# Work schedule rewritten as explicit tables with one entry kind per engine step, and the engines' dispatch loops adapted to it

A Trainium2 kernel in raw Bass, reviewed for correctness before it was run.

## The reference

~~~python
import numpy as np
import jax
import jax.numpy as jnp
def _softmax(x, axis=-1):
    return jax.nn.softmax(x, axis=axis)
def _gelu(x):
    return jax.nn.gelu(x, approximate=True)
def _silu(x):
    return jax.nn.silu(x)
def _sigmoid(x):
    return jax.nn.sigmoid(x)
def _layernorm(x, axis=-1, eps=1e-05):
    m = jnp.mean(x, axis=axis, keepdims=True)
    v = jnp.var(x, axis=axis, keepdims=True)
    return (x - m) / jnp.sqrt(v + eps)
def _scatter_add(tgt, idx, src, axis=0):
    return tgt.at[idx].add(src)
def _segment_sum(src, seg, n):
    return jax.ops.segment_sum(src, seg, n)
kernel_name = 'mk_seq_postln_d1_jaxref_r8_398a40'
def setup_inputs(seed: int=0):
    np.random.seed(seed)
    _w = jnp.asarray
    def _L0_attn_setup():
        import jax, jax.numpy as jnp
        import numpy as np
        D_MODEL = 128
        N_HEADS = 16
        LATENT_HEADS = 8
        LATENT_DIM = 64
        N_LATENTS = 64
        WINDOW = 32
        HEAD_DIM = D_MODEL // N_HEADS
        LAT_HD = LATENT_DIM // LATENT_HEADS
        B, S = (2, 512)
        def _pool_to_latents(x):
            Bx, Sx, C = x.shape
            chunk = max(1, Sx // N_LATENTS)
            return x.reshape(Bx, N_LATENTS, chunk, C).mean(axis=2)
        def _local_window_attn(Q, K, V):
            Bx, H, Sx, D = Q.shape
            W = WINDOW
            nb = Sx // W
            Qb = Q.reshape(Bx, H, nb, W, D)
            Kp = jnp.pad(K, ((0, 0), (0, 0), (W, 0), (0, 0))).reshape(Bx, H, nb + 1, W, D)
            Vp = jnp.pad(V, ((0, 0), (0, 0), (W, 0), (0, 0))).reshape(Bx, H, nb + 1, W, D)
            Kw = jnp.concatenate([Kp[:, :, :-1], Kp[:, :, 1:]], axis=3)
            Vw = jnp.concatenate([Vp[:, :, :-1], Vp[:, :, 1:]], axis=3)
            i = jnp.arange(W)[:, None]
            j = jnp.arange(2 * W)[None, :]
            base = (j > i) & (j <= i + W)
            blk0 = (jnp.arange(nb) > 0)[:, None, None] | (j >= W)[None, :, :]
            mask = base[None, :, :] & blk0
            sc = jnp.einsum('bhnid,bhnjd->bhnij', Qb, Kw) / np.sqrt(D).astype(np.float32)
            sc = jnp.where(mask[None, None], sc, -jnp.inf)
            p = jax.nn.softmax(sc, axis=-1)
            out = jnp.einsum('bhnij,bhnjd->bhnid', p, Vw)
            return out.reshape(Bx, H, Sx, D)
        key = jax.random.key(seed)
        ks = jax.random.split(key, 11)
        std = 0.02
        w = lambda k, shp: jax.random.normal(k, shp, jnp.float32) * std
        return {'x': jax.random.normal(ks[0], (B, S, D_MODEL), jnp.float32), 'wq': w(ks[1], (D_MODEL, D_MODEL)), 'wk': w(ks[2], (D_MODEL, D_MODEL)), 'wv': w(ks[3], (D_MODEL, D_MODEL)), 'wgq': w(ks[4], (D_MODEL, LATENT_DIM)), 'wgk': w(ks[5], (D_MODEL, LATENT_DIM)), 'wgv': w(ks[6], (D_MODEL, LATENT_DIM)), 'r_out_w': w(ks[7], (LATENT_DIM, D_MODEL)), 'gate_local_w': w(ks[8], (N_HEADS, HEAD_DIM)), 'gate_remote_w': w(ks[9], (N_HEADS, HEAD_DIM)), 'w_out': w(ks[10], (D_MODEL, D_MODEL))}
    _L0_attn_in = _L0_attn_setup()
    def _L0_ffn_setup():
        import jax, jax.numpy as jnp
        import numpy as np
        D_IN, D_HID = (128, 512)
        def _ternary(key, shape):
            return jax.random.randint(key, shape, -1, 2).astype(jnp.float32)
        def _tlin(x, w, s):
            return jnp.einsum('bsi,oi->bso', x, w) * s
        key = jax.random.key(seed)
        ks = jax.random.split(key, 12)
        inv = lambda fan: 1.0 / np.sqrt(fan).astype(np.float32)
        return {'x': jax.random.normal(ks[0], (4, 256, D_IN), dtype=jnp.float32), 'w1_w': _ternary(ks[1], (D_HID, D_IN)), 'w1_s': jax.random.uniform(ks[2], (D_HID,), dtype=jnp.float32) * inv(D_IN), 'w2_w': _ternary(ks[3], (D_HID, D_IN)), 'w2_s': jax.random.uniform(ks[4], (D_HID,), dtype=jnp.float32) * inv(D_IN), 'h1_w': _ternary(ks[5], (D_HID, D_HID)), 'h1_s': jax.random.uniform(ks[6], (D_HID,), dtype=jnp.float32) * inv(D_HID), 'h2_w': _ternary(ks[7], (D_HID, D_HID)), 'h2_s': jax.random.uniform(ks[8], (D_HID,), dtype=jnp.float32) * inv(D_HID), 'w3_w': _ternary(ks[9], (D_IN, D_HID)), 'w3_s': jax.random.uniform(ks[10], (D_IN,), dtype=jnp.float32) * inv(D_HID)}
    _L0_ffn_in = _L0_ffn_setup()
    _d = {'L0_attn_x': _L0_attn_in['x'], 'L0_attn_wq': _L0_attn_in['wq'], 'L0_attn_wk': _L0_attn_in['wk'], 'L0_attn_wv': _L0_attn_in['wv'], 'L0_attn_wgq': _L0_attn_in['wgq'], 'L0_attn_wgk': _L0_attn_in['wgk'], 'L0_attn_wgv': _L0_attn_in['wgv'], 'L0_attn_r_out_w': _L0_attn_in['r_out_w'], 'L0_attn_gate_local_w': _L0_attn_in['gate_local_w'], 'L0_attn_gate_remote_w': _L0_attn_in['gate_remote_w'], 'L0_attn_w_out': _L0_attn_in['w_out'], 'L0_ffn_w1_w': _L0_ffn_in['w1_w'], 'L0_ffn_w1_s': _L0_ffn_in['w1_s'], 'L0_ffn_w2_w': _L0_ffn_in['w2_w'], 'L0_ffn_w2_s': _L0_ffn_in['w2_s'], 'L0_ffn_h1_w': _L0_ffn_in['h1_w'], 'L0_ffn_h1_s': _L0_ffn_in['h1_s'], 'L0_ffn_h2_w': _L0_ffn_in['h2_w'], 'L0_ffn_h2_s': _L0_ffn_in['h2_s'], 'L0_ffn_w3_w': _L0_ffn_in['w3_w'], 'L0_ffn_w3_s': _L0_ffn_in['w3_s']}
    _x0 = _d['L0_attn_x']
    _d['L0_attn_x'] = jax.random.normal(jax.random.fold_in(jax.random.key(seed), 1), (2, 1024, 128), dtype=_x0.dtype)
    del _x0
    return _d
def reference(L0_attn_x, L0_attn_wq, L0_attn_wk, L0_attn_wv, L0_attn_wgq, L0_attn_wgk, L0_attn_wgv, L0_attn_r_out_w, L0_attn_gate_local_w, L0_attn_gate_remote_w, L0_attn_w_out, L0_ffn_w1_w, L0_ffn_w1_s, L0_ffn_w2_w, L0_ffn_w2_s, L0_ffn_h1_w, L0_ffn_h1_s, L0_ffn_h2_w, L0_ffn_h2_s, L0_ffn_w3_w, L0_ffn_w3_s):
    def _L0_attn_ref(x, wq, wk, wv, wgq, wgk, wgv, r_out_w, gate_local_w, gate_remote_w, w_out):
        import jax, jax.numpy as jnp
        import numpy as np
        D_MODEL = 128
        N_HEADS = 16
        LATENT_HEADS = 8
        LATENT_DIM = 64
        N_LATENTS = 64
        WINDOW = 32
        HEAD_DIM = D_MODEL // N_HEADS
        LAT_HD = LATENT_DIM // LATENT_HEADS
        B, S = (2, 512)
        def _pool_to_latents(x):
            Bx, Sx, C = x.shape
            chunk = max(1, Sx // N_LATENTS)
            return x.reshape(Bx, N_LATENTS, chunk, C).mean(axis=2)
        def _local_window_attn(Q, K, V):
            Bx, H, Sx, D = Q.shape
            W = WINDOW
            nb = Sx // W
            Qb = Q.reshape(Bx, H, nb, W, D)
            Kp = jnp.pad(K, ((0, 0), (0, 0), (W, 0), (0, 0))).reshape(Bx, H, nb + 1, W, D)
            Vp = jnp.pad(V, ((0, 0), (0, 0), (W, 0), (0, 0))).reshape(Bx, H, nb + 1, W, D)
            Kw = jnp.concatenate([Kp[:, :, :-1], Kp[:, :, 1:]], axis=3)
            Vw = jnp.concatenate([Vp[:, :, :-1], Vp[:, :, 1:]], axis=3)
            i = jnp.arange(W)[:, None]
            j = jnp.arange(2 * W)[None, :]
            base = (j > i) & (j <= i + W)
            blk0 = (jnp.arange(nb) > 0)[:, None, None] | (j >= W)[None, :, :]
            mask = base[None, :, :] & blk0
            sc = jnp.einsum('bhnid,bhnjd->bhnij', Qb, Kw) / np.sqrt(D).astype(np.float32)
            sc = jnp.where(mask[None, None], sc, -jnp.inf)
            p = jax.nn.softmax(sc, axis=-1)
            out = jnp.einsum('bhnij,bhnjd->bhnid', p, Vw)
            return out.reshape(Bx, H, Sx, D)
        Bx, Sx, _ = x.shape
        chunk = max(1, Sx // N_LATENTS)
        Q = (x @ wq).reshape(Bx, Sx, N_HEADS, HEAD_DIM).transpose(0, 2, 1, 3)
        K = (x @ wk).reshape(Bx, Sx, N_HEADS, HEAD_DIM).transpose(0, 2, 1, 3)
        V = (x @ wv).reshape(Bx, Sx, N_HEADS, HEAD_DIM).transpose(0, 2, 1, 3)
        local = _local_window_attn(Q, K, V)
        GQ = (x @ wgq).reshape(Bx, Sx, LATENT_HEADS, LAT_HD).transpose(0, 2, 1, 3)
        GK = _pool_to_latents(x @ wgk).reshape(Bx, N_LATENTS, LATENT_HEADS, LAT_HD).transpose(0, 2, 1, 3)
        GV = _pool_to_latents(x @ wgv).reshape(Bx, N_LATENTS, LATENT_HEADS, LAT_HD).transpose(0, 2, 1, 3)
        lsc = jnp.einsum('bhsd,bhnd->bhsn', GQ, GK) / np.sqrt(LAT_HD).astype(np.float32)
        lmask = jnp.arange(N_LATENTS)[None, :] <= (jnp.arange(Sx) // chunk)[:, None]
        lsc = jnp.where(lmask[None, None], lsc, -jnp.inf)
        lp = jax.nn.softmax(lsc, axis=-1)
        rem = jnp.einsum('bhsn,bhnd->bhsd', lp, GV)
        rem = rem.transpose(0, 2, 1, 3).reshape(Bx, Sx, LATENT_DIM) @ r_out_w
        rem = rem.reshape(Bx, Sx, N_HEADS, HEAD_DIM).transpose(0, 2, 1, 3)
        gl = jax.nn.sigmoid(jnp.einsum('bhsd,hd->bhs', Q, gate_local_w))[..., None]
        gr = jax.nn.sigmoid(jnp.einsum('bhsd,hd->bhs', Q, gate_remote_w))[..., None]
        out = gl * local + gr * rem
        out = out.transpose(0, 2, 1, 3).reshape(Bx, Sx, D_MODEL)
        return out @ w_out
    def _L0_ffn_ref(x, w1_w, w1_s, w2_w, w2_s, h1_w, h1_s, h2_w, h2_s, w3_w, w3_s):
        import jax, jax.numpy as jnp
        import numpy as np
        D_IN, D_HID = (128, 512)
        def _ternary(key, shape):
            return jax.random.randint(key, shape, -1, 2).astype(jnp.float32)
        def _tlin(x, w, s):
            return jnp.einsum('bsi,oi->bso', x, w) * s
        h = jax.nn.silu(_tlin(x, w1_w, w1_s)) * _tlin(x, w2_w, w2_s)
        h = jax.nn.gelu(_tlin(h, h1_w, h1_s), approximate=False)
        h = jax.nn.gelu(_tlin(h, h2_w, h2_s), approximate=False)
        return _tlin(h, w3_w, w3_s)
    x = L0_attn_x
    x = _layernorm(x + _L0_attn_ref(x, L0_attn_wq, L0_attn_wk, L0_attn_wv, L0_attn_wgq, L0_attn_wgk, L0_attn_wgv, L0_attn_r_out_w, L0_attn_gate_local_w, L0_attn_gate_remote_w, L0_attn_w_out), axis=-1)
    x = _layernorm(x + _L0_ffn_ref(x, L0_ffn_w1_w, L0_ffn_w1_s, L0_ffn_w2_w, L0_ffn_w2_s, L0_ffn_h1_w, L0_ffn_h1_s, L0_ffn_h2_w, L0_ffn_h2_s, L0_ffn_w3_w, L0_ffn_w3_s), axis=-1)
    return x
_drawn_inputs = setup_inputs
def setup_inputs(seed=0):
    import zlib
    import numpy as np
    out = dict(_drawn_inputs(seed))
    spreads = {}
    factors = {'L0_attn_wq': 8.0,
     'L0_attn_wk': 8.0,
     'L0_attn_wv': 8.0,
     'L0_attn_wgq': 8.0,
     'L0_attn_wgk': 8.0,
     'L0_attn_wgv': 8.0,
     'L0_attn_r_out_w': 8.0,
     'L0_attn_gate_local_w': 8.0,
     'L0_attn_gate_remote_w': 8.0,
     'L0_attn_w_out': 8.0,
     'L0_ffn_w1_w': 8.0,
     'L0_ffn_w1_s': 8.0,
     'L0_ffn_w2_w': 8.0,
     'L0_ffn_w2_s': 8.0,
     'L0_ffn_h1_w': 8.0,
     'L0_ffn_h1_s': 8.0,
     'L0_ffn_h2_w': 8.0,
     'L0_ffn_h2_s': 8.0,
     'L0_ffn_w3_w': 8.0,
     'L0_ffn_w3_s': 8.0}
    for name, (base, spread) in spreads.items():
        noise = np.random.default_rng([zlib.crc32(name.encode()), seed]).standard_normal(out[name].shape)
        drawn = base * np.exp(spread * noise) if base else spread * noise
        out[name] = jnp.asarray(drawn.astype(out[name].dtype))
    for name, factor in factors.items():
        out[name] = (out[name] * factor).astype(out[name].dtype)
    return out
~~~

## The kernel before

This version passed the check below.

Parts that the change does not touch are left out, as marked.

~~~python
from contextlib import ExitStack
import numpy as np
import concourse.bass as bass
from concourse import mybir
F32 = mybir.dt.float32
BF16 = mybir.dt.bfloat16
F32R = mybir.dt.float32r
I32 = mybir.dt.int32
ALU = mybir.AluOpType
ACT = mybir.ActivationFunctionType
AX = mybir.AxisListType
P = 128
D = 128
W = 32
NA, NC = 4, 4
LC = 2
HD = 8
NL = 64
B, S = 2, 1024
CHUNK = S // NL
TOK = B * S
TILES = TOK // P
BPT = P // W
GT = 4
GROUPS = TILES // GT
GN = GT * P
TPB = S // P
GPB = TPB // GT
GL = GN // CHUNK
HID = 512
M = HID // P
FT = 2
FN = FT * P
FB = TILES // FT
RING = 3
NEG = -1.0e30
FFN_W = (2 * HID, M * HID, M * HID, M * D)
EPS = 1e-5
QK_SCALE = 1.0 / float(np.sqrt(HD))
C_ID, C_WIN, C_WIN0 = 0, 128, 192
C_LAT = 256
LATW = NL + 2 * (S // W - 1)
C_PATT = C_LAT + LATW
C_ONE = C_PATT + 128
C_CM = C_ONE + 32
C_LM = C_CM + NC
C_END = C_LM + LC
def latents(t):
    return GL * ((t // GT) % GPB + 1)
def constants():
    p = np.arange(P)
# ... lines 52 to 54 left out
    j = np.arange(2 * W)
    inside = (j[None] > q[:, None]) & (j[None] <= q[:, None] + W)
    c[:, C_WIN:C_WIN + 64] = np.where(inside, 0.0, NEG)
    c[:, C_WIN0:C_WIN0 + 64] = np.where(inside & (j[None] >= W), 0.0, NEG)
    u = np.arange(LATW) - 2 * (S // W - 1)
    c[:, C_LAT:C_LAT + LATW] = np.where(u[None] <= (q[:, None] // CHUNK), 0.0, NEG)
    cols = np.arange(P)
    same = (a[:, None] == (cols[None] // HD) % NA) & ((q // HD)[:, None] == cols[None] // 32)
    c[:, C_PATT:C_PATT + 128] = same
    c[:, C_ONE:C_ONE + 32] = a[:, None] == (np.arange(32)[None] // HD)
    c[:, C_CM:C_CM + NC] = (q // HD)[:, None] == np.arange(NC)[None]
    c[:, C_LM:C_LM + LC] = (q // HD)[:, None] == np.arange(LC)[None]
    return c
def ring_plan():
    order = []
    for kind, *at in parts_of_work():
        if kind == "proj":
            g, part = at
            order += [(n, g) for n in PROJ[part]]
        elif kind == "flag":
            order.append(("flag", 0))
        elif kind == "ffn":
            order.append(ffn_use(*at))
    return {use: n for n, use in enumerate(u for u in order if u)}
PROJ = (("q", "k"), ("gq", "gkv"), ("v", "zl", "zr"))
def ffn_use(f, stage, j):
    if stage == 3:
        return (("z", f), ("zt", f), None)[j]
    return (("ab", "h1", "h2")[stage], f, j)
def parts_of_work():
    out = [("proj", 0, 0), ("proj", 0, 1), ("proj", 0, 2), ("split", 0), ("scores", 0), ("lscores", 0), ("shift", 0),
           ("split", 1)]
    for t in range(TILES + 4):
        def tile(kind, at):
            return [(kind, at)] if 0 <= at < TILES else []
        def project(tile_of_group, part):
            return [("proj", t // GT + 1, part)] if t % GT == tile_of_group and t // GT + 1 < GROUPS else []
        def ffn(stage, *parts, half, lag=0):
            f = t // 2 - 1 - lag
            return [("ffn", f, stage, j) for j in parts] if t % 2 == half and 0 <= f < FB else []
        out += project(3, 1)
        out += tile("scores", t + 1) + tile("y_norm", t - 1) + tile("lshift", t) + tile("x1_rows", t - 1) + tile("x1_turn", t - 1)
        out += ffn(3, 0, half=0, lag=1) + ffn(1, 1, half=1) + project(2, 0)
        out += tile("turn", t) + tile("x1_lo", t - 1) + tile("lturn", t)
        out += tile("lscores", t + 1)
        out += ffn(0, 0, 1, 2, 3, half=0) + ffn(3, 1, half=1, lag=1)
        out += tile("shift", t + 1) + tile("pv", t) + tile("weigh", t)
        out += ffn(3, 2, half=1, lag=1)
        out += ffn(1, 0, half=0) + ffn(2, 0, half=1)
        out += project(3, 2)
        out += tile("rem", t)
        out += ffn(2, 1, half=1)
        out += tile("y", t)
        if t == 0:
            out += [("check", 0), ("split", 2), ("check", 1), ("split", 3)]
        if t == 1:
            out += [("check", 2), ("check", 3), ("flag",)]
    return out
def seq_block(nc, x_rows, x_cols, proj_w, gates_w, r_out_w, out_w, ffn_w0, ffn_w1, ffn_w2, ffn_w3, scales, consts, out):
    ffn_w = (ffn_w0, ffn_w1, ffn_w2, ffn_w3)
    plan = ring_plan()
    use_at = {n: use for use, n in plan.items()}
    work = parts_of_work()
    with ExitStack() as ctx:
        def sb(name, shape, dt=F32):
            return ctx.enter_context(nc.sbuf_tensor(name, shape, dt))
        def ps(name, shape):
            return ctx.enter_context(nc.psum_tensor(name, shape, F32))
        sems = {}
        def sem(name):
            if name not in sems:
                sems[name] = ctx.enter_context(nc.semaphore(name))
            return sems[name]
        scores_ps = ps("scores_ps", [P, 2, 512])
        lscores_ps = ps("lscores_ps", [P, BPT, LC, NL])
        pv_ps = ps("pv_ps", [P, 4, 128])
        mix_ps = ps("mix_ps", [P, 512])
        ring = [ps(f"ring{i}", [P, 512]) for i in range(RING)]
# ... lines 133 to 139 left out
        wraw = [sb(f"wraw{i}", [P, max(FFN_W)]) for i in range(2)]
        w_hi = [sb(f"w_hi{i}", [P, n], F32R) for i, n in enumerate(FFN_W)]
        w_lo = [sb(f"w_lo{i}", [P, n], F32R) for i, n in enumerate(FFN_W)]
        w_max = sb("w_max", [P, len(FFN_W) + 1])
        flag_max = sb("flag_max", [1, 1])
        flag = sb("flag", [1, 1], I32)
        sc = sb("sc", [P, 4 * M + 1])
        idb = sb("idb", [P, 128], BF16)
        maskb = sb("maskb", [P, 128 + LATW], BF16)
        gpat = sb("gpat", [P, 2, 128])
        negh = sb("negh", [P, FT])
        qa = sb("qa", [P, NA, GN])
        gqa = sb("gqa", [P, NA, GN])
# ... lines 153 to 195 left out
        s_dn = sc[:, 4 * M:4 * M + 1]
        def bank(use):
            return ring[plan[use] % RING]
        def wait_full(eng, use):
            eng.wait_ge(sem(f"{use[0]}_mm"), number(use) + 1)
        def number(use):
            kind, g, *j = use
            return g * {"ab": M, "h1": 2, "h2": 2}[kind] + j[0] if j else g
        def wait_free(pe, use):
            n = plan[use] - RING
            if n < 0:
# ... lines 207 to 224 left out
            for name, value in readers:
                pe.wait_ge(sem(name), value)
        def chunk(f, stage, m):
            return (3 * f + stage) * M + m
        block = ctx.enter_context(nc.Block())
        @block.sync
        def _(sp):
# ... lines 232 to 245 left out
            def store(f):
                sp.wait_ge(sem("fin_ready"), FT * (f + 1))
                sp.dma_start(out.rearrange("(t p) d -> p t d", p=P)[:, f * FT:(f + 1) * FT, :],
                             fin[f % 2][:, :, :]).then_inc(sem(f"out_done{f % 2}"), 16)
            sp.dma_start(wp[:, :, :], proj_w).then_inc(sem("wp_in"), 16)
            load_x_cols(0)
            sp.dma_start(cst[:, :], consts).then_inc(sem("cst_in"), 16)
            sp.dma_start(gw[:, :], gates_w).then_inc(sem("gw_in"), 16)
            sp.dma_start(sc[:, :], scales).then_inc(sem("sc_in"), 16)
            load_ffn(0)
            load_ffn(1)
# ... lines 257 to 265 left out
            load_x_rows(2)
            for f in range(FB):
                if f == 2:
                    load_x_rows(3)
                store(f)
            for i in range(2):
                sp.wait_ge(sem(f"out_done{i}"), 16 * FB // 2)
        @block.gpsimd
        def _(pool):
            for i in range(2):
                pool.memset(vx[i][:, :, :, :, :], 0.0).then_inc(sem("vx_zero"), 1)
            pool.memset(negh[:, :], -0.5).then_inc(sem("negh_set"), 1)
            def front(g):
                if g >= 1:
                    pool.wait_ge(sem("scores_done"), GT * g)
                if g % GPB:
                    pool.wait_ge(sem("kc_ready"), NC * g)
                    pool.tensor_copy(kc[:, :, 0:W], kc[:, :, GN:GN + W]).then_inc(sem("k_front"), 1)
                else:
                    pool.memset(kc[:, :, 0:W], 0.0).then_inc(sem("k_front"), 1)
            def rstd(i, n, var, power, rec, signal):
                pool.wait_ge(sem(var), i + 1)
                if i == 0:
                    pool.wait_ge(sem("negh_set"), 1)
                pool.tensor_tensor(rec, power, negh[:, 0:n], ALU.pow).then_inc(sem(signal), 1)
            def split_w(i):
                n = FFN_W[i]
                pool.wait_ge(sem("w_hi_ready"), i + 1)
                pool.tensor_tensor(w_lo[i][:, :], wraw[i % 2][:, 0:n], w_hi[i][:, :].bitcast(F32), ALU.subtract).then_inc(
                    sem("w_lo_ready"), 1)
            def split_h(f, stage, j):
                pair = chunk(f, stage, 2 * j) // 2
                o = stage % 2
                pool.wait_ge(sem("hi_ready"), pair + 1)
                pool.tensor_tensor(h_lo[o][:, 2 * j:2 * j + 2, :], hf[pair % 2][:, :, :], h_hi[o][:, 2 * j:2 * j + 2, :].bitcast(F32),
                                   ALU.subtract).then_inc(sem("lo_ready"), 1)
            for kind, *at in work:
                if kind == "proj" and at[1] == 0:
                    front(at[0])
                elif kind == "split":
                    split_w(at[0])
                elif kind == "ffn":
                    f, stage, j = at
                    if stage == 0 and j % 2:
                        split_h(f, stage, j // 2)
                    elif stage in (1, 2):
                        split_h(f, stage, j)
                    elif stage == 3 and j == 1:
                        rstd(f, FT, "var2_ready", ve2[:, :], rs2[:, :], "rstd2_ready")
                elif kind == "y_norm":
                    i = at[0] % GT
                    rstd(at[0], 1, "var_ready", ve[:, i:i + 1], rs[:, i:i + 1], "rstd_ready")
        @block.scalar
        def _(act):
            def proj(g, part):
                if part == 0:
                    wait_full(act, ("q", g))
                    if g == 0:
                        act.wait_ge(sem("q_zero"), 1)
                    else:
                        act.wait_ge(sem("scores_done"), GT * g)
                    for a in range(NA):
                        r = slice(32 * a, 32 * a + 32)
                        act.activation(qa[r, a, :], bank(("q", g))[r, :], ACT.Copy, scale=QK_SCALE).then_inc(sem("qa_ready"), 1)
                    if g >= 1:
                        act.wait_ge(sem("zr_mm"), g)
                    act.activation(qt[:, :], bank(("q", g))[:, :], ACT.Copy).then_inc(sem("qt_ready"), 1)
                elif part == 1:
                    wait_full(act, ("gq", g))
                    if g == 0:
                        act.wait_ge(sem("q_zero"), 2)
                    else:
                        act.wait_ge(sem("lscores_done"), GT * g)
                    for a in range(NA):
                        r = slice(32 * a, 32 * a + 32)
                        act.activation(gqa[r, a, :], bank(("gq", g))[r, :], ACT.Copy, scale=QK_SCALE).then_inc(sem("gqa_ready"), 1)
                else:
                    if g >= 2:
                        act.wait_ge(sem("comb_ready"), GT * (g - 1))
                    for i, z in enumerate(("zl", "zr")):
                        wait_full(act, (z, g))
                        act.activation(gate[g % 2][:, i, :], bank((z, g))[:, :], ACT.Tanh, scale=0.5).then_inc(sem("gate_ready"), 1)
            def exp(t):
                act.wait_ge(sem("sub_ready"), t + 1)
                v = pr[t % 2][:, :, :, :]
                act.activation(v, v, ACT.Exp).then_inc(sem("exp_ready"), 1)
            def latent_exp(t):
                act.wait_ge(sem("lsub_ready"), t + 1)
                v = lpr[t % 2][:, :, :, 0:latents(t)]
                act.activation(v, v, ACT.Exp).then_inc(sem("lexp_ready"), 1)
            def upper(f, stage, j):
                n = chunk(f, stage, 2 * j)
                act.wait_ge(sem("hf_ready"), n + 2)
                if j == 0 and f >= 1 and stage == 0:
                    act.wait_ge(sem("z_mm"), f)
                elif j == 0 and f >= 1 and stage == 1:
                    act.wait_ge(sem("h2_mm"), 2 * f)
                elif j == 0 and stage == 2:
                    act.wait_ge(sem("h1_mm"), 2 * (f + 1))
                act.activation(h_hi[stage % 2][:, 2 * j:2 * j + 2, :], hf[n // 2 % 2][:, :, :], ACT.Copy).then_inc(sem("hi_ready"), 1)
            def ffn(f, stage, j):
                if stage == 0:
                    u = f * M + j
                    wait_full(act, ("ab", f, j))
                    if u >= 2:
                        act.wait_ge(sem("hf_ready"), chunk((u - 2) // M, 0, (u - 2) % M) + 1)
                    act.activation(silu[u % 2][:, :], bank(("ab", f, j))[:, 0:FN], ACT.Silu,
                                   scale=sc[:, j:j + 1]).then_inc(sem("silu_ready"), 1)
                    if j == 2:
                        upper(f, stage, 0)
                elif stage in (1, 2):
                    n = chunk(f, stage, 2 * j)
                    wait_full(act, (f"h{stage}", f, j))
                    act.wait_ge(sem("lo_ready"), n // 2 - 1)
                    for i in range(2):
                        m = 2 * j + i
                        act.activation(hf[n // 2 % 2][:, i, :], bank((f"h{stage}", f, j))[:, i * FN:(i + 1) * FN], ACT.Gelu,
                                       scale=s_h[stage - 1][:, m:m + 1]).then_inc(sem("hf_ready"), 1)
                    upper(f, stage, j)
                elif j == 0:
                    wait_full(act, ("z", f))
                    if f >= 1:
                        act.wait_ge(sem("zt_mm"), f)
                    act.activation(zs[:, :], bank(("z", f))[:, 0:FN], ACT.Copy, scale=s_dn).then_inc(sem("zs_ready"), 1)
            def x1_hi_cols(t):
                f, i = t // FT, t % GT
                act.wait_ge(sem("x1t_mm"), t + 1)
                if t % FT == 0 and f >= 2:
                    act.wait_ge(sem("ab_mm"), M * (f - 1))
                act.activation(x1_hi[:, i * P:(i + 1) * P], mix_ps[:, 0:P], ACT.Copy).then_inc(sem("x1_hi_ready"), 1)
            def split_w(i):
                n = FFN_W[i]
                act.wait_ge(sem(f"wraw_in{i % 2}"), 16 * (i // 2 + 1))
                act.activation(w_hi[i][:, :], wraw[i % 2][:, 0:n], ACT.Copy).then_inc(sem("w_hi_ready"), 1)
            act.wait_ge(sem("sc_in"), 16)
            for kind, *at in work:
                if kind == "proj":
                    proj(*at)
                elif kind == "lshift":
                    exp(*at)
                    latent_exp(*at)
                elif kind == "ffn":
                    ffn(*at)
                    if at[1:] == [0, M - 1]:
                        upper(at[0], 0, 1)
                elif kind == "x1_turn":
                    x1_hi_cols(*at)
                elif kind == "split":
                    split_w(*at)
        @block.vector
        def _(dve):
            def constants_on_chip():
                dve.memset(qa[:, :, :], 0.0).then_inc(sem("q_zero"), 1)
                dve.memset(gqa[:, :, :], 0.0).then_inc(sem("q_zero"), 1)
                for i in range(2):
                    dve.memset(gvx[i][:, :, :, :, :], 0.0).then_inc(sem("l_zero"), 1)
                dve.wait_ge(sem("cst_in"), 16)
                dve.tensor_copy(idb[:, :], ident).then_inc(sem("masks_ready"), 1)
                dve.tensor_copy(maskb[:, :], cst[:, C_WIN:C_LAT + LATW]).then_inc(sem("masks_ready"), 1)
                dve.wait_ge(sem("gw_in"), 16)
                for i in range(2):
                    dve.tensor_scalar(gpat[:, i, :], cst[:, C_PATT:C_PATT + 128], gw[:, i:i + 1], None,
                                      ALU.mult).then_inc(sem("gpat_ready"), 1)
            def pool_x(g):
                dve.wait_ge(sem(f"xT_in{g % 2}"), 16 * (g // 2 + 1))
                if g >= 1:
                    dve.wait_ge(sem("gkv_mm"), g)
                dve.tensor_reduce(xpool[:, :], xT[g % 2][:, :].rearrange("p (n c) -> p n c", c=CHUNK),
                                  AX.X, ALU.add).then_inc(sem("xpool_ready"), 1)
            def proj(g, part):
                if part == 0:
                    if g == 0:
                        pool_x(0)
                    wait_full(dve, ("k", g))
                    dve.wait_ge(sem("k_front"), g + 1)
                    for c in range(NC):
                        dve.tensor_scalar(kc[:, c, W:W + GN], bank(("k", g))[:, :], cst[:, C_CM + c:C_CM + c + 1], None,
                                          ALU.mult).then_inc(sem("kc_ready"), 1)
                elif part == 2:
                    wait_full(dve, ("v", g))
                    if g == 0:
# ... lines 447 to 449 left out
                    for a in range(NA):
                        r = slice(32 * a, 32 * a + 32)
                        dve.transpose(vx[g % 2][r, :, :, a, :],
                                      bank(("v", g))[r, :].rearrange("p (b c d) -> p b c d", c=NC, d=HD)).then_inc(sem("vx_ready"), 1)
                else:
                    latents_of(g)
            def latents_of(g):
# ... lines 457 to 460 left out
                for c in range(LC):
                    dve.tensor_scalar(gkc[b % 2][:, c, n0:n0 + GL], bank(("gkv", g))[:, 0:GL],
                                      cst[:, C_LM + c:C_LM + c + 1], 1.0 / CHUNK, ALU.mult, ALU.mult).then_inc(sem("gkc_ready"), 1)
                if g >= 1:
                    dve.wait_ge(sem("gvr_ready"), g)
                dve.tensor_scalar(gvt[:, :], bank(("gkv", g))[:, GL:2 * GL], 1.0 / CHUNK, None, ALU.mult).then_inc(sem("gvt_ready"), 1)
                dve.wait_ge(sem("gvt_ready"), g + 1)
                if g >= 1:
# ... lines 469 to 471 left out
                for a in range(NA):
                    r = slice(32 * a, 32 * a + 32)
                    dve.tensor_copy(gvx[b % 2][r, n0 // 32, :, a, :],
                                    gvr[r, 0:LC * HD].rearrange("p (c d) -> p c d", c=LC)).then_inc(sem("gvx_ready"), 1)
                if g + 1 < GROUPS:
                    pool_x(g + 1)
            def shift(t):
                s = scores_ps[:, :, :].rearrange("p k (r j) -> p (k r) j", j=2 * W)
                dve.wait_ge(sem("scores_done"), t + 1)
# ... lines 481 to 486 left out
                dve.tensor_tensor(pr[t % 2][:, :, :, :].rearrange("p b c j -> p (b c) j"), s,
                                  mx[:, :].unsqueeze(2).to_broadcast([P, BPT * NC, 2 * W]), ALU.subtract).then_inc(sem("sub_ready"), 1)
            def latent_shift(t):
                n = latents(t)
# ... lines 491 to 498 left out
                dve.tensor_tensor(lpr[t % 2][:, :, :, 0:n].rearrange("p b c n -> p (b c) n"), s,
                                  lmx[:, :].unsqueeze(2).to_broadcast([P, BPT * LC, n]), ALU.subtract).then_inc(sem("lsub_ready"), 1)
            def turn(t):
                dve.wait_ge(sem("exp_ready"), t + 1)
                if t >= 1:
                    dve.wait_ge(sem("pv_done"), t)
                dve.transpose(prT[:, :, :, :].rearrange("p c b j -> p b c j"), pr[t % 2][:, :, :, :]).then_inc(sem("prT_ready"), 1)
            def latent_turn(t):
# ... lines 507 to 510 left out
                for c in range(LC):
                    dve.transpose(lprT[:, c, 0:n, :, :].rearrange("p n b q -> p b n q"),
                                  lpr[t % 2][:, :, c, 0:32 * n].rearrange("p b (n j) -> p b n j", j=32)).then_inc(sem("lprT_ready"), 1)
            def weigh(t):
                g, i = t // GT, t % GT
                dve.wait_ge(sem("lpv_done"), t + 1)
# ... lines 517 to 523 left out
                if t >= 1:
                    dve.wait_ge(sem("rem_mm"), t)
                dve.tensor_tensor(remp[:, :], pv_ps[0:64, 2, :], rlden[:, :], ALU.mult).then_inc(sem("remp_ready"), 1)
                dve.wait_ge(sem("rden_ready"), t + 1)
                if t >= 1:
                    dve.wait_ge(sem("comb_ready"), t)
                dve.tensor_tensor(loc[:, :], pv_ps[:, 0, :], rden[:, :], ALU.mult).then_inc(sem("loc_ready"), 1)
                dve.wait_ge(sem("loc_ready"), 2 * t + 1)
                dve.wait_ge(sem("gate_ready"), 2 * (g + 1))
                cols = slice(i * P, (i + 1) * P)
                dve.scalar_tensor_tensor(out=loc[:, :], in0=gate[g % 2][:, 0, cols], scalar=1.0, in1=loc[:, :],
                                         op0=ALU.add, op1=ALU.mult).then_inc(sem("loc_ready"), 1)
            def combine(t):
                g, i = t // GT, t % GT
                cols = slice(i * P, (i + 1) * P)
# ... lines 539 to 541 left out
                dve.scalar_tensor_tensor(out=rmt[:, :], in0=gate[g % 2][:, 1, cols], scalar=1.0, in1=mix_ps[:, 0:P],
                                         op0=ALU.add, op1=ALU.mult).then_inc(sem("rmt_ready"), 1)
                dve.wait_ge(sem("rmt_ready"), t + 1)
                dve.wait_ge(sem("loc_ready"), 2 * t + 2)
                if t >= 1:
                    dve.wait_ge(sem("y_mm"), t)
                dve.tensor_tensor(comb[:, :], loc[:, :], rmt[:, :], ALU.add).then_inc(sem("comb_ready"), 1)
            def norm(i, r, n, stats, mean_var, power, before, after):
                dve.wait_ge(sem(before), i + 1)
                for k in range(n):
# ... lines 552 to 554 left out
                    dve.bn_aggr(mean_var[:, k, :], stats[:, k, :]).then_inc(sem(f"{after}_aggr"), 1)
                dve.wait_ge(sem(f"{after}_aggr"), (i + 1) * n)
                dve.tensor_scalar(power, mean_var[:, :, 1], EPS, None, ALU.add).then_inc(
                    sem("var_ready" if after == "x1" else "var2_ready"), 1)
            def first_norm(t):
                g, i = t // GT, t % GT
                dve.wait_ge(sem("y_mm"), t + 1)
                if i == 0:
                    dve.wait_ge(sem(f"xr_in{g % 2}"), 16 * (g // 2 + 1))
                if t >= GT:
                    dve.wait_ge(sem("x1_ready"), t - GT + 1)
                dve.scalar_tensor_tensor(out=res[:, i, :], in0=mix_ps[:, 0:D], scalar=0.5, in1=xr[g % 2][:, i, :],
                                         op0=ALU.mult, op1=ALU.add).then_inc(sem("res_ready"), 1)
                norm(t, res[:, i:i + 1], 1, st[:, i:i + 1], mv[:, i:i + 1], ve[:, i:i + 1], "res_ready", "x1")
            def x1_rows(t):
                f, i = t // FT, t % GT
                if f >= 4 and t % FT == 0:
                    dve.wait_ge(sem("res2_ready"), f - 3)
                dve.wait_ge(sem("rstd_ready"), t + 1)
                dve.tensor_scalar(x1[(t // GT) % 2][:, i, :], res[:, i, :], mv[:, i, 0:1], rs[:, i:i + 1],
                                  ALU.subtract, ALU.mult).then_inc(sem("x1_ready"), 1)
            def ffn(f, stage, j):
                if stage == 0:
                    n = chunk(f, 0, j)
                    wait_full(dve, ("ab", f, j))
                    dve.wait_ge(sem("silu_ready"), f * M + j + 1)
                    if n >= 4:
                        dve.wait_ge(sem("lo_ready"), n // 2 - 1)
                    dve.scalar_tensor_tensor(out=hf[n // 2 % 2][:, n % 2, :], in0=bank(("ab", f, j))[:, FN:2 * FN],
                                             scalar=sc[:, M + j:M + j + 1], in1=silu[j % 2][:, :],
                                             op0=ALU.mult, op1=ALU.mult).then_inc(sem("hf_ready"), 1)
                elif stage == 3 and j == 1:
                    t = FT * f
                    wait_full(dve, ("zt", f))
                    if f >= 1:
                        dve.wait_ge(sem("fin_ready"), FT * f)
                    dve.tensor_tensor(res2[:, :, :], bank(("zt", f))[:, 0:FN].rearrange("p (i d) -> p i d", i=FT),
                                      x1[(t // GT) % 2][:, t % GT:t % GT + FT, :], ALU.add).then_inc(sem("res2_ready"), 1)
                    norm(f, res2, FT, st2, mv2, ve2[:, :], "res2_ready", "x2")
                elif stage == 3 and j == 2:
                    dve.wait_ge(sem("rstd2_ready"), f + 1)
                    if f >= 2:
                        dve.wait_ge(sem(f"out_done{f % 2}"), 16 * (f // 2))
                    for i in range(FT):
                        dve.tensor_scalar(fin[f % 2][:, i, :], res2[:, i, :], mv2[:, i, 0:1], rs2[:, i:i + 1],
                                          ALU.subtract, ALU.mult).then_inc(sem("fin_ready"), 1)
            def x1_lo_cols(t):
                i = t % GT
                dve.wait_ge(sem("x1_hi_ready"), t + 1)
                cols = slice(i * P, (i + 1) * P)
                dve.tensor_tensor(x1_lo[:, cols], mix_ps[:, 0:P], x1_hi[:, cols].bitcast(F32), ALU.subtract).then_inc(
                    sem("x1_lo_ready"), 1)
            def check_w(i):
                dve.wait_ge(sem("w_lo_ready"), i + 1)
                dve.tensor_reduce(w_max[:, i:i + 1], w_lo[i][:, :].bitcast(F32), AX.X, ALU.max,
                                  apply_absolute_value=True).then_inc(sem("w_max_ready"), 1)
            def flag_rows():
                n = len(FFN_W)
                dve.wait_ge(sem("w_max_ready"), n)
                dve.tensor_reduce(w_max[:, n:n + 1], w_max[:, 0:n], AX.X, ALU.max).then_inc(sem("w_max_ready"), 1)
                wait_full(dve, ("flag", 0))
                dve.tensor_reduce(flag_max[:, :], bank(("flag", 0))[0:1, 0:P], AX.X, ALU.max).then_inc(sem("flag_max_ready"), 1)
                dve.wait_ge(sem("flag_max_ready"), 1)
                dve.tensor_scalar(flag[:, :], flag_max[:, :], 0.0, None, ALU.is_gt).then_inc(sem("flag_ready"), 1)
            constants_on_chip()
            dve.wait_ge(sem("sc_in"), 16)
            for kind, *at in work:
                if kind == "proj":
                    proj(*at)
                elif kind == "shift":
                    shift(*at)
                elif kind == "lshift":
                    latent_shift(*at)
                elif kind == "ffn":
                    ffn(*at)
                elif kind == "weigh":
                    weigh(*at)
                elif kind == "rem":
                    combine(*at)
                elif kind == "y_norm":
                    first_norm(*at)
                elif kind == "x1_rows":
                    x1_rows(*at)
                elif kind == "x1_lo":
                    x1_lo_cols(*at)
                elif kind == "turn":
                    turn(*at)
                elif kind == "lturn":
                    latent_turn(*at)
                elif kind == "check":
                    check_w(*at)
                elif kind == "flag":
                    flag_rows()
        @block.tensor
        def _(pe):
            def proj(g, part):
                cols = xT[g % 2][:, :]
                if part == 0:
                    pe.wait_ge(sem(f"xT_in{g % 2}"), 16 * (g // 2 + 1))
                for kind in PROJ[part]:
                    if kind == "gkv":
                        pe.wait_ge(sem("xpool_ready"), g + 1)
# ... lines 657 to 660 left out
                    wait_free(pe, (kind, g))
                    o = bank((kind, g))
                    if kind == "gkv":
                        pe.matmul(o[:, 0:GL], wp[:, 4, :], xpool[:, :], start=True, stop=True)
                        mm = pe.matmul(o[:, GL:2 * GL], wp[:, 5, :], xpool[:, :], start=True, stop=True)
                    elif kind in ("zl", "zr"):
                        mm = pe.matmul(o[:, :], gpat[:, ("zl", "zr").index(kind), :], qt[:, :], start=True, stop=True)
                    else:
                        mm = pe.matmul(o[:, :], wp[:, {"q": 0, "k": 1, "v": 2, "gq": 3}[kind], :], cols, start=True, stop=True)
                    mm.then_inc(sem(f"{kind}_mm"), 1)
            def scores(t):
                g, i = t // GT, t % GT
                if t == 0:
# ... lines 674 to 681 left out
                for k in range(2):
                    if k == 0 and first:
                        for b in range(2):
                            m = maskb[:, 64 * (1 - b):64 * (1 - b) + 64].unsqueeze(1).to_broadcast([P, NC, 2 * W])
                            pe.matmul(scores_ps[:, 0, 256 * b:256 * b + 256], idb[:, :], m, start=(b == 0), stop=False,
                                      skip_group_check=True)
                    else:
                        m = maskb[:, 0:64].unsqueeze(1).to_broadcast([P, 2 * NC, 2 * W])
                        pe.matmul(scores_ps[:, k, :], idb[:, :], m, start=True, stop=False, skip_group_check=True)
# ... lines 691 to 696 left out
            def latent_scores(t):
# ... lines 698 to 713 left out
                mm.then_inc(sem("lscores_done"), 1)
            def pv(t):
                g, i = t // GT, t % GT
                pe.wait_ge(sem("prT_ready"), t + 1)
# ... lines 718 to 760 left out
            def y(t):
# ... lines 762 to 765 left out
                pe.matmul(mix_ps[:, 0:D], comb[:, :], wo[:, :], start=True, stop=True).then_inc(sem("y_mm"), 1)
            def x1_turn(t):
                pe.wait_ge(sem("res_ready"), t + 1)
                pe.wait_ge(sem("x1_ready"), t + 1)
                pe.transpose(mix_ps[:, 0:P], x1[(t // GT) % 2][:, t % GT, :], ident).then_inc(sem("x1t_mm"), 1)
            def products(o, w, cols, hi, lo, first):
                for k, c in enumerate(cols):
                    if first is not None and k % 2 == 0:
                        pe.wait_ge(sem("hi_ready"), first + k // 2 + 1)
                    pe.matmul(o, w_hi[w][:, c], hi[k], start=(k == 0), stop=False)
                for k, c in enumerate(cols):
                    if first is not None and k % 2 == 0:
                        pe.wait_ge(sem("lo_ready"), first + k // 2 + 1)
                    if k == len(cols) - 1:
                        with pe.If(general[0] != 0):
# ... lines 781 to 784 left out
                return mm
            def ffn(f, stage, j):
                use = ffn_use(f, stage, j)
                if stage == 0:
                    if j == 0:
                        pe.wait_ge(sem("x1_hi_ready"), FT * (f + 1))
                        pe.wait_ge(sem("x1_lo_ready"), FT * (f + 1))
                    wait_free(pe, use)
                    x = slice((f % 2) * FN, (f % 2 + 1) * FN)
                    for i in range(2):
# ... lines 795 to 797 left out
                elif stage < 3 or j == 0:
                    wait_free(pe, use)
                    src, n = (stage - 1) % 2, HID if stage < 3 else D
                    for i in range(2 if stage < 3 else 1):
# ... lines 802 to 804 left out
                        mm = products(bank(use)[:, i * FN:(i + 1) * FN], stage, cols, [h_hi[src][:, k, :] for k in range(M)],
                                      [h_lo[src][:, k, :] for k in range(M)], first)
                    mm.then_inc(sem(f"{use[0]}_mm"), 1)
                elif j == 1:
                    pe.wait_ge(sem("zs_ready"), f + 1)
                    wait_free(pe, use)
                    for i in range(FT):
                        mm = pe.transpose(bank(use)[:, i * P:(i + 1) * P], zs[:, i * P:(i + 1) * P], ident)
                    mm.then_inc(sem("zt_mm"), 1)
            general = []
            def flag_load():
                pe.wait_ge(sem("w_max_ready"), len(FFN_W) + 1)
                wait_free(pe, ("flag", 0))
                n = len(FFN_W)
                pe.transpose(bank(("flag", 0))[0:1, 0:P], w_max[:, n:n + 1], ident).then_inc(sem("flag_mm"), 1)
                pe.wait_ge(sem("flag_ready"), 1)
                general.append(pe.value_load(flag[0:1, 0:1], min_val=0, max_val=1))
# ... lines 822 to 841 left out
def kernel(**inputs):
# ... lines 843 to 873 left out
    args = [nc.dram_tensor(k, v.shape, mybir.dt.from_np(v.dtype), kind="ExternalInput").ap() for k, v in arrays.items()]
    args.append(nc.dram_tensor("out", (TOK, D), F32, kind="ExternalOutput").ap())
# ... lines 876 to 879 left out
~~~

## The change

The schedule that the four compute engines walk was built by small helper functions, and one entry such as `ffn` or `lshift` made several engines act at once. The new version writes the order as flat tables (`START`, `EVEN`, `ODD`, `BESIDES`) in which each engine's share, `split` and `flag` apart, has its own kind: `act`, `mul`, `hi`, `lo`, `norm2`, `rstd2`, `fin`, `exp`, `lexp`, `proj_act`, `proj_dve`, `front`, `combine` and others. Each of these steps can then be moved by itself without changing the order of the other engines' steps. The VectorE `ffn` function is split into `multiply`, `second_norm` and `final` to match.

~~~diff
--- before.py
+++ after.py
@@ -74,42 +74,56 @@
         elif kind == "flag":
             order.append(("flag", 0))
         elif kind == "ffn":
             order.append(ffn_use(*at))
-    return {use: n for n, use in enumerate(u for u in order if u)}
+    return {use: n for n, use in enumerate(order)}
 PROJ = (("q", "k"), ("gq", "gkv"), ("v", "zl", "zr"))
 def ffn_use(f, stage, j):
     if stage == 3:
-        return (("z", f), ("zt", f), None)[j]
+        return ("z", f) if j == 0 else ("zt", f)
     return (("ab", "h1", "h2")[stage], f, j)
+EVEN = (
+    ("scores", 1), ("y_norm", -1), ("rstd", -1), ("exp", 0), ("lshift", 0), ("lexp", 0), ("x1_rows", -1), ("x1_turn", -1),
+    ("x1_hi", -1), ("ffn", 2, 3, 0), ("act", 2, 3, 0), ("proj", 0), ("front", 0), ("proj_act", 0), ("proj_dve", 0),
+    ("turn", 0), ("x1_lo", -1), ("lturn", 0), ("lscores", 1),
+    ("ffn", 1, 0, 0), ("act", 1, 0, 0), ("mul", 1, 0), ("ffn", 1, 0, 1), ("act", 1, 0, 1), ("mul", 1, 1),
+    ("ffn", 1, 0, 2), ("act", 1, 0, 2), ("mul", 1, 2), ("hi", 1, 0, 0), ("lo", 1, 0, 0),
+    ("ffn", 1, 0, 3), ("act", 1, 0, 3), ("mul", 1, 3), ("hi", 1, 0, 1), ("lo", 1, 0, 1),
+    ("shift", 1), ("pv", 0), ("weigh", 0), ("ffn", 1, 1, 0), ("act", 1, 1, 0), ("hi", 1, 1, 0), ("lo", 1, 1, 0),
+    ("rem", 0), ("combine", 0), ("y", 0),
+)
+ODD = (
+    ("proj", 1), ("proj_act", 1), ("proj_dve", 1),
+    ("scores", 1), ("y_norm", -1), ("rstd", -1), ("exp", 0), ("lshift", 0), ("lexp", 0), ("x1_rows", -1), ("x1_turn", -1),
+    ("x1_hi", -1), ("ffn", 1, 1, 1), ("act", 1, 1, 1), ("hi", 1, 1, 1), ("lo", 1, 1, 1), ("turn", 0), ("x1_lo", -1), ("lturn", 0),
+    ("lscores", 1), ("ffn", 2, 3, 1), ("norm2", 2), ("rstd2", 2), ("shift", 1), ("pv", 0), ("weigh", 0), ("fin", 2),
+    ("ffn", 1, 2, 0), ("act", 1, 2, 0), ("hi", 1, 2, 0), ("lo", 1, 2, 0), ("proj", 2), ("proj_act", 2), ("proj_dve", 2),
+    ("rem", 0), ("combine", 0), ("ffn", 1, 2, 1), ("act", 1, 2, 1), ("hi", 1, 2, 1), ("y", 0), ("lo", 1, 2, 1),
+)
+START = (
+    ("proj", 0), ("front", 0), ("proj_act", 0), ("proj_dve", 0), ("proj", 1), ("proj_act", 1), ("proj_dve", 1),
+    ("proj", 2), ("proj_act", 2), ("proj_dve", 2), ("split", 0), ("scores", 0), ("lscores", 0), ("shift", 0), ("split", 1),
+)
+BESIDES = {
+    0: (("check", 0), ("split", 2), ("check", 1), ("split", 3)),
+    1: (("check", 2), ("check", 3), ("flag", 0)),
+}
+FFN_KINDS = ("ffn", "act", "mul", "hi", "lo", "norm2", "rstd2", "fin")
+PROJ_KINDS = ("proj", "proj_act", "proj_dve", "front")
 def parts_of_work():
-    out = [("proj", 0, 0), ("proj", 0, 1), ("proj", 0, 2), ("split", 0), ("scores", 0), ("lscores", 0), ("shift", 0),
-           ("split", 1)]
+    out = [(kind, 0, part) if kind in PROJ_KINDS else (kind, part) for kind, part in START]
     for t in range(TILES + 4):
-        def tile(kind, at):
-            return [(kind, at)] if 0 <= at < TILES else []
-        def project(tile_of_group, part):
-            return [("proj", t // GT + 1, part)] if t % GT == tile_of_group and t // GT + 1 < GROUPS else []
-        def ffn(stage, *parts, half, lag=0):
-            f = t // 2 - 1 - lag
-            return [("ffn", f, stage, j) for j in parts] if t % 2 == half and 0 <= f < FB else []
-        out += project(3, 1)
-        out += tile("scores", t + 1) + tile("y_norm", t - 1) + tile("lshift", t) + tile("x1_rows", t - 1) + tile("x1_turn", t - 1)
-        out += ffn(3, 0, half=0, lag=1) + ffn(1, 1, half=1) + project(2, 0)
-        out += tile("turn", t) + tile("x1_lo", t - 1) + tile("lturn", t)
-        out += tile("lscores", t + 1)
-        out += ffn(0, 0, 1, 2, 3, half=0) + ffn(3, 1, half=1, lag=1)
-        out += tile("shift", t + 1) + tile("pv", t) + tile("weigh", t)
-        out += ffn(3, 2, half=1, lag=1)
-        out += ffn(1, 0, half=0) + ffn(2, 0, half=1)
-        out += project(3, 2)
-        out += tile("rem", t)
-        out += ffn(2, 1, half=1)
-        out += tile("y", t)
-        if t == 0:
-            out += [("check", 0), ("split", 2), ("check", 1), ("split", 3)]
-        if t == 1:
-            out += [("check", 2), ("check", 3), ("flag",)]
+        for kind, at, *more in (EVEN, ODD)[t % 2]:
+            if kind in FFN_KINDS:
+                f = t // 2 - at
+                if 0 <= f < FB:
+                    out.append((kind, f, *more))
+            elif kind in PROJ_KINDS:
+                if t % GT >= 2 and t // GT + 1 < GROUPS:
+                    out.append((kind, t // GT + 1, at))
+            elif 0 <= t + at < TILES:
+                out.append((kind, t + at))
+        out += BESIDES.get(t, ())
     return out
 def seq_block(nc, x_rows, x_cols, proj_w, gates_w, r_out_w, out_w, ffn_w0, ffn_w1, ffn_w2, ffn_w3, scales, consts, out):
     ffn_w = (ffn_w0, ffn_w1, ffn_w2, ffn_w3)
     plan = ring_plan()
@@ -299,21 +313,17 @@
                 pool.wait_ge(sem("hi_ready"), pair + 1)
                 pool.tensor_tensor(h_lo[o][:, 2 * j:2 * j + 2, :], hf[pair % 2][:, :, :], h_hi[o][:, 2 * j:2 * j + 2, :].bitcast(F32),
                                    ALU.subtract).then_inc(sem("lo_ready"), 1)
             for kind, *at in work:
-                if kind == "proj" and at[1] == 0:
+                if kind == "front":
                     front(at[0])
                 elif kind == "split":
                     split_w(at[0])
-                elif kind == "ffn":
-                    f, stage, j = at
-                    if stage == 0 and j % 2:
-                        split_h(f, stage, j // 2)
-                    elif stage in (1, 2):
-                        split_h(f, stage, j)
-                    elif stage == 3 and j == 1:
-                        rstd(f, FT, "var2_ready", ve2[:, :], rs2[:, :], "rstd2_ready")
-                elif kind == "y_norm":
+                elif kind == "lo":
+                    split_h(*at)
+                elif kind == "rstd2":
+                    rstd(at[0], FT, "var2_ready", ve2[:, :], rs2[:, :], "rstd2_ready")
+                elif kind == "rstd":
                     i = at[0] % GT
                     rstd(at[0], 1, "var_ready", ve[:, i:i + 1], rs[:, i:i + 1], "rstd_ready")
         @block.scalar
         def _(act):
@@ -370,19 +380,16 @@
                     if u >= 2:
                         act.wait_ge(sem("hf_ready"), chunk((u - 2) // M, 0, (u - 2) % M) + 1)
                     act.activation(silu[u % 2][:, :], bank(("ab", f, j))[:, 0:FN], ACT.Silu,
                                    scale=sc[:, j:j + 1]).then_inc(sem("silu_ready"), 1)
-                    if j == 2:
-                        upper(f, stage, 0)
                 elif stage in (1, 2):
                     n = chunk(f, stage, 2 * j)
                     wait_full(act, (f"h{stage}", f, j))
                     act.wait_ge(sem("lo_ready"), n // 2 - 1)
                     for i in range(2):
                         m = 2 * j + i
                         act.activation(hf[n // 2 % 2][:, i, :], bank((f"h{stage}", f, j))[:, i * FN:(i + 1) * FN], ACT.Gelu,
                                        scale=s_h[stage - 1][:, m:m + 1]).then_inc(sem("hf_ready"), 1)
-                    upper(f, stage, j)
                 elif j == 0:
                     wait_full(act, ("z", f))
                     if f >= 1:
                         act.wait_ge(sem("zt_mm"), f)
@@ -398,18 +405,19 @@
                 act.wait_ge(sem(f"wraw_in{i % 2}"), 16 * (i // 2 + 1))
                 act.activation(w_hi[i][:, :], wraw[i % 2][:, 0:n], ACT.Copy).then_inc(sem("w_hi_ready"), 1)
             act.wait_ge(sem("sc_in"), 16)
             for kind, *at in work:
-                if kind == "proj":
+                if kind == "proj_act":
                     proj(*at)
-                elif kind == "lshift":
+                elif kind == "exp":
                     exp(*at)
+                elif kind == "lexp":
                     latent_exp(*at)
-                elif kind == "ffn":
+                elif kind == "act":
                     ffn(*at)
-                    if at[1:] == [0, M - 1]:
-                        upper(at[0], 0, 1)
-                elif kind == "x1_turn":
+                elif kind == "hi":
+                    upper(*at)
+                elif kind == "x1_hi":
                     x1_hi_cols(*at)
                 elif kind == "split":
                     split_w(*at)
         @block.vector
@@ -572,33 +580,32 @@
                     dve.wait_ge(sem("res2_ready"), f - 3)
                 dve.wait_ge(sem("rstd_ready"), t + 1)
                 dve.tensor_scalar(x1[(t // GT) % 2][:, i, :], res[:, i, :], mv[:, i, 0:1], rs[:, i:i + 1],
                                   ALU.subtract, ALU.mult).then_inc(sem("x1_ready"), 1)
-            def ffn(f, stage, j):
-                if stage == 0:
-                    n = chunk(f, 0, j)
-                    wait_full(dve, ("ab", f, j))
-                    dve.wait_ge(sem("silu_ready"), f * M + j + 1)
-                    if n >= 4:
-                        dve.wait_ge(sem("lo_ready"), n // 2 - 1)
-                    dve.scalar_tensor_tensor(out=hf[n // 2 % 2][:, n % 2, :], in0=bank(("ab", f, j))[:, FN:2 * FN],
-                                             scalar=sc[:, M + j:M + j + 1], in1=silu[j % 2][:, :],
-                                             op0=ALU.mult, op1=ALU.mult).then_inc(sem("hf_ready"), 1)
-                elif stage == 3 and j == 1:
-                    t = FT * f
-                    wait_full(dve, ("zt", f))
-                    if f >= 1:
-                        dve.wait_ge(sem("fin_ready"), FT * f)
-                    dve.tensor_tensor(res2[:, :, :], bank(("zt", f))[:, 0:FN].rearrange("p (i d) -> p i d", i=FT),
-                                      x1[(t // GT) % 2][:, t % GT:t % GT + FT, :], ALU.add).then_inc(sem("res2_ready"), 1)
-                    norm(f, res2, FT, st2, mv2, ve2[:, :], "res2_ready", "x2")
-                elif stage == 3 and j == 2:
-                    dve.wait_ge(sem("rstd2_ready"), f + 1)
-                    if f >= 2:
-                        dve.wait_ge(sem(f"out_done{f % 2}"), 16 * (f // 2))
-                    for i in range(FT):
-                        dve.tensor_scalar(fin[f % 2][:, i, :], res2[:, i, :], mv2[:, i, 0:1], rs2[:, i:i + 1],
-                                          ALU.subtract, ALU.mult).then_inc(sem("fin_ready"), 1)
+            def multiply(f, j):
+                n = chunk(f, 0, j)
+                wait_full(dve, ("ab", f, j))
+                dve.wait_ge(sem("silu_ready"), f * M + j + 1)
+                if n >= 4:
+                    dve.wait_ge(sem("lo_ready"), n // 2 - 1)
+                dve.scalar_tensor_tensor(out=hf[n // 2 % 2][:, n % 2, :], in0=bank(("ab", f, j))[:, FN:2 * FN],
+                                         scalar=sc[:, M + j:M + j + 1], in1=silu[j % 2][:, :],
+                                         op0=ALU.mult, op1=ALU.mult).then_inc(sem("hf_ready"), 1)
+            def second_norm(f):
+                t = FT * f
+                wait_full(dve, ("zt", f))
+                if f >= 1:
+                    dve.wait_ge(sem("fin_ready"), FT * f)
+                dve.tensor_tensor(res2[:, :, :], bank(("zt", f))[:, 0:FN].rearrange("p (i d) -> p i d", i=FT),
+                                  x1[(t // GT) % 2][:, t % GT:t % GT + FT, :], ALU.add).then_inc(sem("res2_ready"), 1)
+                norm(f, res2, FT, st2, mv2, ve2[:, :], "res2_ready", "x2")
+            def final(f):
+                dve.wait_ge(sem("rstd2_ready"), f + 1)
+                if f >= 2:
+                    dve.wait_ge(sem(f"out_done{f % 2}"), 16 * (f // 2))
+                for i in range(FT):
+                    dve.tensor_scalar(fin[f % 2][:, i, :], res2[:, i, :], mv2[:, i, 0:1], rs2[:, i:i + 1],
+                                      ALU.subtract, ALU.mult).then_inc(sem("fin_ready"), 1)
             def x1_lo_cols(t):
                 i = t % GT
                 dve.wait_ge(sem("x1_hi_ready"), t + 1)
                 cols = slice(i * P, (i + 1) * P)
@@ -618,19 +625,23 @@
                 dve.tensor_scalar(flag[:, :], flag_max[:, :], 0.0, None, ALU.is_gt).then_inc(sem("flag_ready"), 1)
             constants_on_chip()
             dve.wait_ge(sem("sc_in"), 16)
             for kind, *at in work:
-                if kind == "proj":
+                if kind == "proj_dve":
                     proj(*at)
                 elif kind == "shift":
                     shift(*at)
                 elif kind == "lshift":
                     latent_shift(*at)
-                elif kind == "ffn":
-                    ffn(*at)
+                elif kind == "mul":
+                    multiply(*at)
+                elif kind == "norm2":
+                    second_norm(*at)
+                elif kind == "fin":
+                    final(*at)
                 elif kind == "weigh":
                     weigh(*at)
-                elif kind == "rem":
+                elif kind == "combine":
                     combine(*at)
                 elif kind == "y_norm":
                     first_norm(*at)
                 elif kind == "x1_rows":
~~~

## The check

The check is the build for the chip, then a run in the instruction-level simulator with its race detector on. The run must end, and the outputs must be finite and agree with the reference within bounds. The ways it can end:

A. it passes
B. a data race: two accesses to the same memory (SBUF, PSUM or DRAM) that nothing orders, a PSUM bank conflict among them
C. a semaphore race: a wait that different increments can meet, or an increment or clear that is not ordered with a wait and can change what the wait sees
D. deadlock or hang: instructions wait on each other for ever, whether the build finds the cycle, the simulator stops, or the run times out
E. NaN or inf turns up in an output or on the way
F. wrong values: finite, but they differ from the reference by more than the check allows
G. a read of memory that was never written or still holds another tile's data, or an access out of bounds
H. the build refuses the kernel: no space, an operand or instruction that the hardware rules do not allow, or a check of the builder such as low-precision accumulation
I. the chip stops the program with an error

## The review, before the run

No instruction, wait or increment inside a step is edited. What can break is each engine's order, the number of times a step is emitted, its arguments, and the PSUM ring plan, which is derived from the same list. Each engine runs its own stream, so the old and new lists are compared engine by engine.

**TensorE.**
- Even trips, old: scores t+1, x1_turn t-1, ffn(3,0), proj part 0, lscores t+1, ffn(0,0..3), pv, ffn(1,0), rem, y. `EVEN` filtered to these kinds gives the same order.
- Odd trips, old: proj 1, scores, x1_turn, ffn(1,1), lscores, ffn(3,1), pv, ffn(2,0), proj 2, rem, ffn(2,1), y. `ODD` matches.
- The old ("ffn", f, 3, 2) emitted nothing on TensorE, so dropping it is neutral.

**ScalarE.**
- Even: exp, lexp, x1_hi, act(3,0), proj_act 0, act(0,0..2), hi(0,0), act(0,3), hi(0,1), act(1,0), hi(1,0). The old code called `upper` after j == 2, after j == M-1 and after each Gelu pair. The places agree.
- Odd: proj_act 1, exp, lexp, x1_hi, act/hi(1,1), act/hi(2,0), proj_act 2, act/hi(2,1). Same as before.

**VectorE.**
- Even: y_norm, lshift, x1_rows, proj_dve 0, turn, x1_lo, lturn, four `mul`, shift, weigh, combine.
- Odd: proj_dve 1, y_norm, lshift, x1_rows, turn, x1_lo, lturn, norm2, shift, weigh, fin, proj_dve 2, combine. Both match.
- The bodies of `multiply`, `second_norm` and `final` are the old branches unchanged. No call to the removed `ffn` remains.

**GpSimd.**
- Even: rstd, front, lo(0,0), lo(0,1), lo(1,0). Odd: rstd, lo(1,1), rstd2, lo(2,0), lo(2,1).
- The old `split_h(f, stage, j // 2)` for j = 1, 3 gave the same indices 0 and 1.

**Trip limits.**
- Old lag 0 is f = t//2 - 1 and lag 1 is t//2 - 2; the tables use 1 and 2. With t up to 19, f reaches 7 = FB-1 for both.
- `t % GT >= 2` lets part 0 through only at t%4 == 2 (in `EVEN`) and parts 1 and 2 only at t%4 == 3 (in `ODD`). This gives g = 1, 2, 3 once each; `START` covers g = 0.

**Counts.** Per f there are four `mul` and eight Gelu increments, so 12 on `hf_ready`, matching `chunk` = (3f + stage)*4 + m. There are six `hi` and six `lo`, matching pair = chunk//2. `fin_ready` gets FT per f.

**Two engines on `hf_ready`.** The last Gelu pair of f ends at 12f+12, and `upper(f,2,1)` waits for n+2 = 12f+12 before ScalarE reaches the next Silu. `multiply(f+1,0)` waits for that Silu, so the increments stay ordered as before.

**Ring plan.** The sequence of PSUM uses equals the TensorE order above. `ffn_use` no longer returns None, and stage 3 is emitted only with j = 0 and 1, so `zt` gets one number. `RING`, `wait_free` and its readers are untouched, so no bank is reused earlier than before.

**hf, h_hi, h_lo, silu and mix_ps.** Their writers, readers and guards keep the same order and thresholds, so no new race or unwritten read appears. The arithmetic is unchanged.

**START and BESIDES.** Every `START` entry is a pair, and the comprehension adds the group 0 only for `PROJ_KINDS`. Split, check and flag keep their order, and the flag still precedes the first ffn at t = 2.

**Least trust.** The flag entry changes from `("flag",)` to `("flag", 0)`. VectorE calls `flag_rows()` without arguments, and `ring_plan` ignores the extra value. The TensorE dispatch is left out of the text. If it wrote `flag_load(*at)`, the extra argument would stop the build, but the VectorE style suggests a bare call. That loop must also still key on `proj`, `ffn` and `rem`, and all three kinds survive.

A 95%, B 0.5%, C 0.5%, D 1.5%, E 0.3%, F 0.5%, G 0.2%, H 1.8%, I 0.2%.

Forecast: A

## The result

The version passed the check.

## Which parts matter

Each of these was run through the same check:

- the change without its part at lines 78 to 78 (from `return {use: n for n, use in enumerate(u for u in order if u)}`) of the kernel before: passed the check

## Why

The change passes because it renames who reads which entry and leaves each engine's instruction stream as it was. No wait, increment or operand inside a step is edited. For the parts in view, filtering the new list by engine gives the old sequence, and the kernel before passed the same check.

**One old entry, several engines.** An old `("ffn", f, 0, 2)` made TensorE multiply, ScalarE run `Silu` and then `upper(f, 0, 0)`, and VectorE multiply. In `EVEN` these are `("ffn", 1, 0, 2), ("act", 1, 0, 2), ("mul", 1, 2), ("hi", 1, 0, 0)`, followed by the GpSimd `("lo", 1, 0, 0)` that the old code emitted at j = 1. Each engine acts on the kinds that its own loop names, and the table lists those in the engine's old order.

A lost entry could have hung the kernel. Without `("mul", 1, 3)`, `hf_ready` would stand at 3 while ScalarE, in `upper(0, 0, 1)`, waits for n + 2 = 4. The Gelu increments that could raise it come later on ScalarE itself, and the multiplies of f = 1 wait for a later `Silu` there. Not run.

**Counts on `hf_ready`.** VectorE gives four increments per f and ScalarE eight, which makes the 12 that `chunk` assumes. `upper(f, 0, 1)` waits for 12f+4 before the first Gelu, and `upper(f, 2, 1)` waits for 12f+12 before the next `Silu`. `multiply` waits for `silu_ready`, so the two engines take turns.

**Lag numbers.** `f = t // 2 - at` uses 1 for the old lag 0 and 2 for the old lag 1. `("norm2", 2)` and `("fin", 2)` both reach f = 0 at t = 5, with norm2 first.

Had `fin` carried 1, `final(0)` would stand at t = 3 on VectorE, waiting for `rstd2_ready`. GpSimd raises that only after `var2_ready`, which `second_norm(0)` raises at t = 5, later on VectorE. That is a deadlock. Not run.

**Projection trips.** `t % GT >= 2` in the alternating tables admits part 0 at t = 2, 6, 10 and parts 1 and 2 at t = 3, 7, 11. That gives g = 1, 2, 3 once each. With `>= 1`, parts 1 and 2 would also be emitted at t = 1, before part 0. Not run.

**Ring numbers.** `ring_plan` now enumerates every use, because `ffn_use` no longer yields None. A kept `("ffn", f, 3, 2)` would now map to `("zt", f)` a second time: the dictionary would keep the later number and leave the earlier one without a use. The table has no such entry, since the old third step is now `fin`, which the plan ignores.

The run with `enumerate(u for u in order if u)` put back also passed. That agrees with the filter having nothing left to remove. It says nothing about the tables.

**Not settled.** The TensorE dispatch loop is among the lines left out. The pass shows that it works with the new kinds and with `("flag", 0)`, so it does not hand that entry's argument to `flag_load()`, which takes none. No run alters a table entry, so the claims about slips rest on reading alone.

## On a chip

The PSUM page of the Trainium skill says that two engines touching one bank and quadrant at once raise an error on the chip, reads against reads included. In the code shown, the ScalarE and VectorE reads of an `ab` bank are kept apart by `silu_ready`, and those of `mix_ps` in the x1 split by `x1_hi_ready`; accesses in the lines left out could not be checked. No chip run is shown.

## The review in hindsight

The forecast of A was right. The deciding step was to filter both lists by engine and compare the sequences one engine at a time: "Each engine runs its own stream, so the old and new lists are compared engine by engine." Once the four streams agreed, the earlier pass spoke strongly for the new version.

The trip limits and the count of 12 on `hf_ready` checked two further ways in which such a table can go wrong. The claim that dropping None leaves the ring plan unchanged is consistent with the run that restored the filter.

The least-trusted place, the argument of the flag entry, depended on lines left out. The review said so and gave it a small chance. The pass shows that it does no harm.

## What to carry to other kernels

When a shared schedule is split into one entry kind per engine, filter the old and new lists by engine and compare order, arguments and number of emissions. If every stream is the same and no step body changed, the earlier pass is strong evidence, not proof. Check separately whatever else is derived from the list, such as a bank plan numbered by position, because a duplicated or dropped entry can change its numbers. Recount the trip guards and lags at the first and last trip.
